# A change to a kernel

A Trainium2 kernel in Tile for eight cores. Each change is traced through the code before it is run; then its result is given, and at the end why.

## The inputs

From the reference program:

~~~python
kernel_name = 'mk_macaron_d1_jaxref_r8_93d57e'
_drawn_inputs = setup_float32
def setup_float32(seed: int=0):
    np.random.seed(seed)
    _w = jnp.asarray
    def _L0_attn_setup():
        import jax, jax.numpy as jnp
        import numpy as np
        B, L, IN_DIM = (4, 256, 128)
        H, D = (16, 64)
        OUT_DIM = 128
        key = jax.random.key(0)
        k1, k2, k3 = jax.random.split(key, 3)
        inputs = jax.random.normal(k1, (B, L, IN_DIM), dtype=jnp.float32)
        W_qkv = jax.random.normal(k2, (IN_DIM, 3 * H * D), dtype=jnp.float32) * IN_DIM ** (-0.5)
        W_out = jax.random.normal(k3, (H * D, OUT_DIM), dtype=jnp.float32) * (H * D) ** (-0.5)
        return {'inputs': inputs, 'W_qkv': W_qkv, 'W_out': W_out}
    _L0_attn_in = _L0_attn_setup()
    def _L0_ffn_setup():
        import jax, jax.numpy as jnp
        import numpy as np
        E, K = (8, 4)
        B, S, D = (4, 128, 128)
        H = D * 2 * 4 // 3
        def _swiglu(u, w1, w2, w3):
            h = jnp.einsum('...d,hd->...h', u, w1)
            v = jnp.einsum('...d,hd->...h', u, w2)
            return jnp.einsum('...h,dh->...d', jax.nn.sigmoid(h) * h * v, w3)
        key = jax.random.key(0)
        ks = jax.random.split(key, 9)
        std = 0.02
        return {'x': jax.random.normal(ks[0], (B, S, D), jnp.float32), 'Wg': jax.random.normal(ks[1], (E, D), jnp.float32) * std, 'routing_bias': jnp.zeros((E,), jnp.float32), 'W1': jax.random.normal(ks[2], (E, H, D), jnp.float32) * std, 'W2': jax.random.normal(ks[3], (E, H, D), jnp.float32) * std, 'W3': jax.random.normal(ks[4], (E, D, H), jnp.float32) * std, 'Ws1': jax.random.normal(ks[5], (H, D), jnp.float32) * std, 'Ws2': jax.random.normal(ks[6], (H, D), jnp.float32) * std, 'Ws3': jax.random.normal(ks[7], (D, H), jnp.float32) * std}
    _L0_ffn_in = _L0_ffn_setup()
    _d = {'L0_attn_inputs': _L0_attn_in['inputs'], 'L0_attn_W_qkv': _L0_attn_in['W_qkv'], 'L0_attn_W_out': _L0_attn_in['W_out'], 'L0_ffn_Wg': _L0_ffn_in['Wg'], 'L0_ffn_routing_bias': _L0_ffn_in['routing_bias'], 'L0_ffn_W1': _L0_ffn_in['W1'], 'L0_ffn_W2': _L0_ffn_in['W2'], 'L0_ffn_W3': _L0_ffn_in['W3'], 'L0_ffn_Ws1': _L0_ffn_in['Ws1'], 'L0_ffn_Ws2': _L0_ffn_in['Ws2'], 'L0_ffn_Ws3': _L0_ffn_in['Ws3']}
    _x0 = _d['L0_attn_inputs']
    _d['L0_attn_inputs'] = jax.random.normal(jax.random.fold_in(jax.random.key(0), 1), (4, 512, 128), dtype=_x0.dtype)
    del _x0
    return _d
def setup_float32(seed=0):
    import zlib
    import numpy as np
    out = dict(_drawn_inputs(seed))
    spreads = {'L0_ffn_routing_bias': (0.0, 0.8)}
    factors = {'L0_ffn_Wg': 8.0,
     'L0_ffn_W1': 8.0,
     'L0_ffn_W2': 8.0,
     'L0_ffn_W3': 8.0,
     'L0_ffn_Ws1': 6.105,
     'L0_ffn_Ws2': 6.013,
     'L0_ffn_Ws3': 6.045}
    for name, (base, spread) in spreads.items():
        noise = np.random.default_rng([zlib.crc32(name.encode()), seed]).standard_normal(out[name].shape)
        drawn = base * np.exp(spread * noise) if base else spread * noise
        out[name] = jnp.asarray(drawn.astype(out[name].dtype))
    for name, factor in factors.items():
        out[name] = (out[name] * factor).astype(out[name].dtype)
    return out
def setup_inputs():
    return {k: jnp.asarray(v).astype(jnp.bfloat16) for k, v in setup_float32(0).items()}
~~~

## The kernel

This version passes the check below. Parts that the changes do not touch are left out, as marked.

~~~python
import numpy as np
import concourse.bass as bass
import concourse.tile as tile
from concourse import mybir
from concourse.masks import make_identity
from concourse.libnrt import PhysicalAddress, get_dma_mask_from_physical
F32, BF16, I32 = mybir.dt.float32, mybir.dt.bfloat16, mybir.dt.int32
ACT = mybir.ActivationFunctionType
ALU = mybir.AluOpType
AX = mybir.AxisListType
ENG = mybir.EngineType
GROUP = [list(range(8))]
H = 341
C, CS = 115, 113
OWN = (CS, CS, C)
W2O, W3O, WP = C + 1, 2 * C + 2, 2 * C + 2 + 128
def input_shard_spec():
    every = ("core_a", "core_b", "hbm")
    return {
        "L0_attn_inputs": (("core_a", "core_b"), "hbm", None),
        "L0_attn_W_out": ("hbm", None),
        "L0_ffn_W1": (every, None, None),
        "L0_ffn_W2": (every, None, None),
        "L0_ffn_W3": (every, None, None),
    }
def mask_table():
    return np.triu(np.ones((128, 128), np.float32))
def kernel(tc, ins, outs):
    nc = tc.nc
    ins = {k: v[tuple(slice(None) for _ in v.shape)] for k, v in ins.items()}
    out = outs[0][:, :, :]
    with (
        tc.sbuf_pool(name="const", bufs=1) as const,
        tc.psum_pool(name="ps", bufs=1) as ps,
    ):
        k = Kernel()
        k.tc, k.nc, k.ins, k.out, k.const, k.ps = tc, nc, ins, out, const, ps
        k.every = [const.tile([128, 8, WP], BF16, name=f"every{c}") for c in range(3)]
        k.xrecv = [const.tile([128, 128], BF16, name=f"xrecv{t}") for t in range(2)]
        k.yrecv = [const.tile([128, 128], BF16, name=f"yrecv{t}") for t in range(2)]
        k.orecv = [const.tile([128, 8, 128], BF16, name=f"orecv{t}") for t in range(2)]
        with tc.collective(
            replica_groups=GROUP,
            shared_outs=[e[:] for e in k.every + k.xrecv + k.yrecv + k.orecv],
            sems=9,
        ) as cc:
            k.cc = cc
            k.s_w, k.s_x, k.s_y, k.s_o = cc.sems[0:3], cc.sems[3:5], cc.sems[5:7], cc.sems[7:9]
            with tc.manual_schedule(engines={ENG.PE, ENG.Activation, ENG.DVE, ENG.Pool, ENG.SP}):
                k.run()
BIAS = {'weights': -0.9, 'ln a': 8.1, 'shared': 1.8, 'gate a': 7.9, 'xw 0': 4.3, 'ffn a0': 10.9, 'xw 1': -1.9, 'ffn a1': -6.5, 'G': 4.3, 'ln b0': 1.9, 'ln b1': -6.7, 'u 0': 5.3, 'v 0': -6.0, 'u 1': -14.8, 'v 1': 0.2, 'A1 0': -5.4, 'A1 1': -1.9, 'A2 0': 3.4, 'A2 1': 1.7, 'A3 0': 7.9, 'A3 1': 10.9, 'B1 0': 8.4, 'B1 1': 6.6, 'B2 0': 5.4, 'B2 1': 1.0, 'B3 0': 5.9, 'B3 1': -1.0, 'B4 0': 6.9, 'B4 1': 6.9, 'o 0': 4.3, 'o 1': 11.5, 'ln c0': 11.2, 'ln c1': 8.7, 'gate c0': 11.7, 'ffn c0': 3.1, 'gate c1': 0.9, 'ffn c1': -0.5}
class Task:
    __slots__ = ("eng", "dur", "fn", "deps", "succ", "banks", "at", "lat", "rank", "i", "start", "end", "used", "group")
    def __init__(self, i, eng, dur, fn, banks, at, lat):
        self.i, self.eng, self.dur, self.fn, self.banks, self.at, self.lat = i, eng, dur, fn, banks, at, lat
        self.deps, self.succ, self.rank = set(), set(), None
        self.start = self.end = self.used = None
class Plan:
    LAT = {"pe": 0.19, "dve": 0.15, "act": 0.17, "pool": 0.15, "sp": 0.1}
    def __init__(self, banks):
        self.tasks, self.readers, self.writers, self.ready = [], {}, {}, {}
        self.banks, self.users, self.B = banks, {}, {}
        self.group = ""
    def arrives(self, key, at):
        self.ready[key] = at
    def add(self, eng, dur, fn, r=(), w=(), acc=(), bank=(), at=0.0, lat=None):
        t = Task(len(self.tasks), eng, dur, fn, tuple(bank), at, lat)
        t.group = self.group
        for k in r:
            t.at = max(t.at, self.ready.get(k, 0.0))
            t.deps |= set(self.writers.get(k, ()))
            self.readers.setdefault(k, []).append(t)
        for k in acc:
            t.deps |= set(self.readers.get(k, ()))
            self.writers.setdefault(k, []).append(t)
        for k in w:
            t.deps |= set(self.readers.get(k, ())) | set(self.writers.get(k, ()))
            self.writers[k], self.readers[k] = [t], []
        t.deps.discard(t)
        for b in t.banks:
            self.users.setdefault(b, []).append(t)
        self.tasks.append(t)
        return t
    def latency(self, a, b):
        if a.lat is not None:
            return a.lat
        if a.used == "pe" and b.eng == "pe":
            return 0.0
        return self.LAT[a.used]
    def rank(self):
        for t in self.tasks:
            for d in t.deps:
                d.succ.add(t)
        for t in reversed(self.tasks):
            dur = min(t.dur.values()) if isinstance(t.dur, dict) else t.dur
            lat = t.lat if t.lat is not None else 0.17
            t.rank = dur + max((n.rank + lat for n in t.succ), default=0.0)
        for t in self.tasks:
            t.rank += BIAS.get(t.group, 0.0)
    def run(self, free, heat=None):
        self.rank()
        free = dict(free)
# ... lines 103 to 105 left out
        left = {b: len(u) for b, u in self.users.items()}
# ... lines 107 to 109 left out
        while cand:
# ... lines 111 to 156 left out
            for n in t.succ:
                waiting[n] -= 1
                if not waiting[n]:
                    cand.append(n)
        assert all(t.start is not None for t in self.tasks)
# ... lines 162 to 170 left out
def dve_ps(n):
    return (64 + n) / 960
def act_ps(n):
    return 0.051 + n / 1200
def cols(n, k=1):
    return k * (n * 0.000513 + 0.003)
class Kernel:
    def pair_put(self, dst, src, sem):
        for arm in self.tc.SwitchCoreId([ENG.Pool], n=128):
            me = arm.pa.phys
            to = PhysicalAddress.from_phys(me ^ 1)
            mask = get_dma_mask_from_physical(me, me ^ 1)
            self.cc.remote_dma(dst, src, remote_sem=sem, pid=to.pnc, routing_id=to.rid, dma_engine_mask=mask)
    def f32(self, key):
        return self.plan.B[key]
    def b16(self, key):
        return self.plan.B[key][:].bitcast(BF16)
    def layernorm(self, x, xk, t, tag, rstd):
        nc, add = self.nc, self.plan.add
        st = self.sb([128, 6], F32, f"st{tag}")
# ... lines 191 to 207 left out
    def newton(self, mv, rs, tag):
        nc, add = self.nc, self.plan.add
# ... lines 210 to 218 left out
        def steps():
            g.tensor_scalar(out=rs[:].bitcast(I32), in0=z[:], scalar1=-1.0, scalar2=float(0x5F3759DF),
                            op0=ALU.mult, op1=ALU.add)
            for _ in range(2):
                g.tensor_tensor(out=q[:], in0=rs[:], in1=rs[:], op=ALU.mult)
                g.tensor_tensor(out=q[:], in0=q[:], in1=v[:], op=ALU.mult)
                g.tensor_scalar(out=q[:], in0=q[:], scalar1=-0.5, scalar2=1.5, op0=ALU.mult, op1=ALU.add)
                g.tensor_tensor(out=rs[:], in0=rs[:], in1=q[:], op=ALU.mult)
        add("pool", 2.4, steps, r=[f"nz{tag}", f"nv{tag}"], w=[f"rs{tag}"])
    def router(self, xT, xk, tag, scale, wt):
        nc, add = self.nc, self.plan.add
        n = len(xT)
        gate, top, ex, sel, th, den = (
            self.sb([128, n, 8], F32, f"{m}{tag}") for m in ("gate", "top", "ex", "sel", "th", "den"))
        tot = self.sb([128, n], F32, f"tot{tag}")
        gk = f"gp{tag}"
        def gates():
            for t in range(n):
                nc.tensor.matmul(self.f32(gk)[:, t * 8:t * 8 + 8], lhsT=xT[t], rhs=self.wgT[:], start=True, stop=True)
        def tops():
            for t in range(n):
                nc.vector.max(out=top[:, t, :], in_=gate[:, t, :])
        def k(m):
            return m + tag
        add("pe", 0.03 * n, gates, r=xk + ["wgT"], w=[gk], bank=[gk])
        add("dve", 0.085, lambda: nc.vector.tensor_tensor(
            out=gate[:], in0=self.f32(gk)[:, 0:8 * n].rearrange("p (t e) -> p t e", t=n),
            in1=self.biasb[:].unsqueeze(1).to_broadcast([128, n, 8]), op=ALU.add),
            r=[gk, "biasb"], w=[k("gate")], bank=[gk])
        add("dve", 0.077 * n, tops, r=[k("gate")], w=[k("top")])
        add("dve", 0.085, lambda: nc.vector.tensor_tensor(
            out=ex[:], in0=gate[:], in1=top[:, :, 0:1].to_broadcast([128, n, 8]), op=ALU.subtract),
            r=[k("gate"), k("top")], w=[k("ex")])
        add("dve", 0.085, lambda: nc.vector.tensor_tensor(
            out=sel[:], in0=gate[:], in1=top[:, :, 3:4].to_broadcast([128, n, 8]), op=ALU.is_ge),
            r=[k("gate"), k("top")], w=[k("sel")])
        add("act", 0.107, lambda: nc.scalar.activation(out=th[:], in_=ex[:], func=ACT.Tanh, scale=0.5),
            r=[k("ex"), "tab"], w=[k("th")])
        add("dve", 0.077, lambda: nc.vector.tensor_scalar(
            out=den[:], in0=th[:], scalar1=-1.0, scalar2=1.0, op0=ALU.mult, op1=ALU.add), r=[k("th")], w=[k("den")])
        add("dve", 0.13, lambda: nc.vector.reciprocal(out=den[:], in_=den[:]), r=[k("den")], w=[k("dinv")])
        add("dve", 0.085, lambda: nc.vector.scalar_tensor_tensor(
            out=ex[:], in0=th[:], scalar=1.0, in1=den[:], op0=ALU.add, op1=ALU.mult),
            r=[k("th"), k("dinv"), k("ex")], w=[k("e")])
        add("dve", 0.085, lambda: nc.vector.tensor_tensor(out=sel[:], in0=sel[:], in1=ex[:], op=ALU.mult),
            r=[k("sel"), k("e")], w=[k("se")])
        add("dve", 0.085, lambda: nc.vector.tensor_reduce(out=tot[:], in_=sel[:], axis=AX.X, op=ALU.add),
            r=[k("se")], w=[k("tot")])
        add("dve", 0.081, lambda: nc.vector.reciprocal(out=tot[:], in_=tot[:]), r=[k("tot")], w=[k("rtot")])
        add("dve", 0.13, lambda: nc.vector.scalar_tensor_tensor(
            out=wt[:], in0=sel[:], scalar=scale, in1=tot[:].unsqueeze(2).to_broadcast([128, n, 8]),
            op0=ALU.mult, op1=ALU.mult), r=[k("se"), k("rtot")], w=[k("w")])
    def wsl(self, e, c, lo, n, rows=128):
        return self.shared[0:rows, c, lo:lo + n] if e < 0 else self.every[c][0:rows, e, lo:lo + n]
    def wkeys(self, unit):
        return sorted({f"shared{c}" if e < 0 else f"every{c}" for e, c in unit})
    def hidden(self, tag, unit, xT, xk, rhs, rk):
        nc, add = self.nc, self.plan.add
        m = len(unit)
        n = m * 128
        s = self.sb([128, 512], BF16, f"s{tag}")
        g = self.sb([128, 512], BF16, f"g{tag}")
        def mm(key, lo, src):
            def fn():
                for i, (e, c) in enumerate(unit):
                    nc.tensor.matmul(self.f32(key)[0:C, i * 128:(i + 1) * 128], lhsT=self.wsl(e, c, lo, C), rhs=src(e),
                                     start=True, stop=True)
            return fn
        a, b = f"h1{tag}", f"h2{tag}"
        add("pe", cols(128, m), mm(a, 0, lambda e: xT), r=[xk] + self.wkeys(unit), w=[a], bank=[a])
        add("act", act_ps(n), lambda: nc.scalar.activation(
            out=s[0:C, 0:n], in_=self.f32(a)[0:C, 0:n], func=ACT.Silu), r=[a, "tab"], w=[f"s{tag}"], bank=[a])
        add("pe", cols(128, m), mm(b, W2O, rhs), r=rk + [a] + self.wkeys(unit), w=[b], bank=[b])
        add("dve", dve_ps(n), lambda: nc.vector.tensor_tensor(
            out=g[0:C, 0:n], in0=s[0:C, 0:n], in1=self.f32(b)[0:C, 0:n], op=ALU.mult),
            r=[f"s{tag}", b], w=[f"g{tag}"], bank=[b])
        return g
    def w3(self, acc, g, gk, unit, sel, last):
        def fn():
            for i in sel:
                e, c = unit[i]
                first = acc not in self.begun
                self.begun.add(acc)
                self.left[acc] -= 1
                self.nc.tensor.matmul(
                    self.f32(acc)[:, 0:128], lhsT=g[0:C, i * 128:(i + 1) * 128],
                    rhs=self.wsl(e, c, W3O, 128, C), start=first, stop=self.left[acc] == 0, skip_group_check=True)
        self.left[acc] = self.left.get(acc, 0) + len(sel)
        self.plan.add("pe", cols(128, len(sel)), fn, r=[gk] + self.wkeys([unit[i] for i in sel]), acc=[acc], bank=[acc])
    def sb(self, shape, dt, name):
        return self.const.tile(shape, dt, name=name)
    def heat(self, bank, n):
        for _ in range(n):
            self.nc.tensor.matmul(bank[:, 0:256], lhsT=self.warm[:, 0:128], rhs=self.warm[:, 0:256],
                                  start=True, stop=True)
    def run(self):
        nc, cc, ins, sb = self.nc, self.cc, self.ins, self.sb
        banks = [self.ps.tile([128, 512], F32, name=f"bank{i}") for i in range(8)]
        plan = self.plan = Plan(banks)
        add = plan.add
        self.begun, self.left = set(), {}
        nc.scalar.preload_act_table_set("natural_log_exp_and_others")
        raw1, raw3 = {}, {}
        for k in "es":
            for m in "12":
                raw1[k + m] = sb([128, 3, 128], BF16, f"raw{k}{m}")
            raw3[k] = sb([128, H], BF16, f"raw{k}3")
        mine = [sb([128, WP], BF16, f"mine{c}") for c in range(3)]
        self.shared = shared = sb([128, 3, WP], BF16, "shared")
        self.warm = sb([128, 512], BF16, "warm")
        nc.vector.memset(self.warm[:], 0.0)
# ... lines 330 to 334 left out
        def rows(w):
            return bass.AP(tensor=w.tensor, offset=w.offset, ap=[[128, C], [CS * 128, 3], [1, 128]])
        x0 = sb([128, 2, 128], BF16, "x0")
        nc.sync.dma_start(out=raw1["e1"][0:C], in_=rows(ins["L0_ffn_W1"][0]))
        nc.scalar.dma_start(out=raw1["e2"][0:C], in_=rows(ins["L0_ffn_W2"][0]))
        nc.sync.dma_start(out=raw3["e"][:], in_=ins["L0_ffn_W3"][0])
        nc.scalar.dma_start(out=x0[:], in_=ins["L0_attn_inputs"][0].rearrange("(t p) d -> p t d", t=2))
        nc.sync.dma_start(out=raw1["s1"][0:C], in_=rows(ins["L0_ffn_Ws1"]))
        nc.sync.dma_start(out=raw1["s2"][0:C], in_=rows(ins["L0_ffn_Ws2"]))
        nc.sync.dma_start(out=raw3["s"][:], in_=ins["L0_ffn_Ws3"])
        plan.arrives("rawe", 3.3)
        plan.arrives("x0", 3.4)
        plan.arrives("raws", 4.8)
        self.ident = ident = sb([128, 128], BF16, "ident")
        make_identity(nc, ident[:])
        wg = sb([8, 128], BF16, "wg")
        nc.gpsimd.dma_start(out=wg[:], in_=ins["L0_ffn_Wg"])
        self.biasb = sb([128, 8], BF16, "biasb")
        nc.gpsimd.dma_start(
            out=self.biasb[:], in_=ins["L0_ffn_routing_bias"].unsqueeze(0).to_broadcast([128, 8]))
        plan.arrives("wg", 4.8)
        plan.arrives("biasb", 5.0)
        half = nc.gpsimd.snap(nc.gpsimd.partition_id() % 2)
        halfv = nc.vector.snap(nc.vector.partition_id() % 2)
        wqkv = sb([128, 3, 512], BF16, "wqkv")
        wv = ins["L0_attn_W_qkv"].rearrange("d (t two c) -> two d t c", t=3, two=2)
        mask = sb([128, 128], BF16, "mask")
        table = nc.inline_tensor(mask_table().astype(mybir.dt.np(BF16)), name="causal_table")
        wo = sb([128, 4, 128], BF16, "wo")
        vaug = sb([128, 4, 8, 65], BF16, "vaug")
        self.wgT = sb([128, 8], BF16, "wgT")
        def prep(k, c, dst, key, engs):
            n = OWN[c]
            pk = f"pw{k}{c}"
            def turn():
                p = self.b16(pk)
                nc.tensor.transpose(p[:, 0:C], raw1[k + "1"][0:C, c, :], ident[0:C, 0:C])
                nc.tensor.transpose(p[:, W2O:W2O + C], raw1[k + "2"][0:C, c, :], ident[0:C, 0:C])
                nc.tensor.transpose(p[0:n, W3O:WP], raw3[k][:, c * CS:c * CS + n], ident[:])
            def out(e):
                copy = nc.vector.tensor_copy if e == "dve" else nc.scalar.copy
                p = self.b16(pk)
                copy(dst[:, 0:W3O].rearrange("p (m n) -> p m n", m=2)[:, :, 0:C],
                     p[:, 0:W3O].rearrange("p (m n) -> p m n", m=2)[:, :, 0:C])
                copy(dst[0:n, W3O:], p[0:n, W3O:WP])
            add("pe", 0.3, turn, r=[f"raw{k}", "ident"], w=[pk], bank=[pk])
            add(None, {e: {"dve": 0.32, "act": 0.4}[e] for e in engs}, out, r=[pk], w=[key], bank=[pk])
        incs = [0, 0, 0]
        def gather(c):
            def fn():
                incs[c] = cc.remote_dma_broadcast_einops(
                    self.every[c][:], mine[c][:], remote_sem=self.s_w[c], repeat="R p f -> S p R f")
            add("pool", 0.1, fn, r=[f"mine{c}"], w=[f"sent{c}"])
        plan.group = "weights"
# ... lines 389 to 391 left out
        def loads():
            nc.gpsimd.dma_start(out=wqkv[:], in_=wv[bass.ds(half, 1)].rearrange("o d t c -> (o d) t c"))
            nc.gpsimd.dma_start(out=mask[:], in_=table[:, :])
            nc.gpsimd.dma_start(out=wo[:], in_=ins["L0_attn_W_out"].rearrange("(c p) d -> p c d", p=128))
            nc.gpsimd.memset(vaug[:, :, :, 64:65], 1.0)
        add("pool", 2.0, loads, r=["sent0", "sent1", "sent2"], w=["loads"])
        for c in range(3):
            add("pool", 0.1, lambda c=c: cc.wait_inc(self.s_w[c], incs[c], acquire=[self.every[c][:]]),
                r=["loads"], w=[f"every{c}"], at=(6.6, 8.7, 10.8)[c])
        plan.arrives("wqkv", 13.2)
        plan.arrives("mask", 13.4)
        plan.arrives("wo", 14.2)
        plan.group = "ln a"
        xT = [sb([128, 128], BF16, f"xTa{t}") for t in range(2)]
# ... lines 406 to 410 left out
        plan.group = "shared"
# ... lines 412 to 417 left out
        plan.group = "gate a"
# ... lines 419 to 424 left out
        def scale_x(t, q):
            key = f"xb{t}{q}"
            wb = sb([128, 512], BF16, f"wb{t}{q}")
            def mm():
                for i in range(4):
                    nc.tensor.matmul(
                        self.f32(key)[:, i * 128:(i + 1) * 128],
                        lhsT=wt[:, t, q * 4 + i:q * 4 + i + 1].to_broadcast([128, 128]),
                        rhs=ident[:], start=True, stop=True)
# ... lines 434 to 455 left out
        plan.group = "G"
        wT = [sb([128, 4, 128], BF16, f"wT{m}") for m in range(2)]
        G = sb([128, 8, 128], BF16, "G")
        for m in range(2):
            def turn(m=m):
                for c in range(4):
                    nc.tensor.transpose(
                        self.b16(f"wt{m}")[:, c * 128:(c + 1) * 128], wqkv[:, m, c * 128:(c + 1) * 128], ident[:])
# ... lines 464 to 467 left out
        for a in range(2):
            def mm(a=a):
                for c in range(4):
                    nc.tensor.matmul(
                        self.f32(f"gm{a}")[:, c * 128:(c + 1) * 128], lhsT=wT[0][a * 64:(a + 1) * 64, c, :],
                        rhs=wT[1][a * 64:(a + 1) * 64, c, :], start=True, stop=True, skip_group_check=True)
# ... lines 474 to 478 left out
        xa = [sb([128, 2, 128], BF16, f"xa{t}") for t in range(2)]
        xsend = [sb([128, 128], BF16, f"xsend{t}") for t in range(2)]
        def exchange(kind, t, dst, src, sem):
            add("pool", 0.35, lambda: self.pair_put(dst, src, sem), r=[f"{kind}send{t}"], w=[f"{kind}put{t}"], lat=0.4)
            add("pool", 0.1, lambda: cc.wait_inc(sem, 16, acquire=[dst]), r=[f"{kind}put{t}"], w=[f"{kind}recv{t}"])
        for t in range(2):
            plan.group = f"ln b{t}"
# ... lines 486 to 495 left out
        uT = [sb([128, 8, 2, 128], BF16, f"uT{t}") for t in range(2)]
        onorm = [sb([128, 2, 8, 64], BF16, f"onorm{t}") for t in range(2)]
        oT = [sb([128, 4, 2, 128], BF16, f"oT{t}") for t in range(2)]
        x2 = sb([128, 2, 128], F32, "x2")
        both = {"act": act_ps(512), "dve": dve_ps(512)}
        def u_mm(t, p):
            key = f"u{t}{p}"
            def mm():
                for i in range(2):
                    nc.tensor.matmul(self.f32(key)[:, i * 256:(i + 1) * 256], lhsT=G[:, 2 * p + i, :],
                                     rhs=xa[t][:].rearrange("p s n -> p (s n)"), start=True, stop=True)
            add("pe", cols(256, 2), mm, r=[f"xa{t}", "G0", "G1"], w=[key], bank=[key])
            add(None, both, lambda e: self.copy(
                e, uT[t][:, 2 * p:2 * p + 2].rearrange("p h s n -> p (h s n)"), self.f32(key)[:]),
                r=[key], w=[f"uT{t}{p}"], bank=[key])
        def v_mm(s, t):
            key = f"v{s}{t}"
            add("pe", cols(512), lambda: nc.tensor.matmul(
                self.f32(key)[:], lhsT=xa[t][:, s, :], rhs=wqkv[:, 2, :], start=True, stop=True),
                r=[f"xa{t}", "wqkv", "loads"], w=[key], bank=[key])
            add(None, both, lambda e: self.copy(
                e, vaug[:, 2 * s + t, :, 0:64], self.f32(key)[:].rearrange("p (h f) -> p h f", h=8)),
                r=[key, "loads"], w=[f"vaug{s}{t}"], bank=[key])
        UNITS = {
# ... lines 520 to 522 left out
        WIDE = ("A1", "B1", "B2")
        MASKED = ("A1", "A2", "B2", "B4")
        def scores(kind, n):
            s, tk, tq = UNITS[kind]
            key = f"{kind}{n}"
            kv = xa[tk][:, s, :]
            P = sb([128, 512], BF16, f"P{key}")
            heads = [2 * n, 2 * n, 2 * n + 1, 2 * n + 1] if kind in WIDE else [4 * n + j for j in range(4)]
            def mm():
                if kind in WIDE:
                    for i in range(2):
                        nc.tensor.matmul(self.f32(key)[:, i * 256:(i + 1) * 256], lhsT=kv,
                                         rhs=uT[tq][:, 2 * n + i, :, :], start=True, stop=True)
                else:
                    nc.tensor.matmul(self.f32(key)[:], lhsT=kv, rhs=uT[tq][:, 4 * n:4 * n + 4, 1, :],
                                     start=True, stop=True)
            add("pe", cols(512), mm, r=[f"xa{tk}"] + sorted({f"uT{tq}{h // 2}" for h in heads}), w=[key], bank=[key])
            add("act", act_ps(512), lambda: nc.scalar.activation(
                out=P[:], in_=self.f32(key)[:], func=ACT.Exp, scale=0.125), r=[key, "tab"], w=[f"P{key}"], bank=[key])
            if kind in MASKED:
                step = 2 if kind in WIDE else 1
                d = P[:].rearrange("p (j n) -> p j n", n=128)[:, 0:4:step, :]
                m = mask[:].unsqueeze(1).to_broadcast([128, 4 // step, 128])
                add(None, {"dve": 0.2, "pool": 0.63} if step == 2 else {"dve": 0.335},
                    lambda e: (nc.vector if e == "dve" else nc.gpsimd).tensor_tensor(out=d, in0=d, in1=m, op=ALU.mult),
                    r=[f"P{key}", "mask", "loads"], w=[f"P{key}m"])
            pk = f"P{key}m" if kind in MASKED else f"P{key}"
            for half_ in range(2):
                pair = heads[2 * half_] // 2
                js = range(4) if kind in WIDE else range(2 * half_, 2 * half_ + 2)
                if kind in WIDE and half_:
                    break
                okey = f"o{tq}{pair}"
                def pv(js=js, okey=okey):
                    for j in js:
                        h, sq = heads[j], (j % 2 if kind in WIDE else 1)
                        o = self.f32(okey)[:, 0:260].rearrange("p (i s f) -> p i s f", i=2, s=2)
                        first = okey not in self.begun
                        self.begun.add(okey)
                        nc.tensor.matmul(
                            o[:, h % 2, sq, :], lhsT=P[:, j * 128:(j + 1) * 128], rhs=vaug[:, 2 * s + tk, h, :],
                            start=first, stop=True, skip_group_check=True)
                add("pe", 0.066 * len(js), pv, r=[pk, f"vaug{s}{tk}"], acc=[okey], bank=[okey])
        def norm(t, p):
            okey = f"o{t}{p}"
            r = sb([128, 2, 2], F32, f"r{t}{p}")
            def o():
                return self.f32(okey)[:, 0:260].rearrange("p (i s f) -> p i s f", i=2, s=2)
            add("dve", 0.09, lambda: nc.vector.reciprocal(out=r[:], in_=o()[:, :, :, 64]),
                r=[okey], w=[f"r{t}{p}"], bank=[okey])
            add("dve", 0.335, lambda: nc.vector.tensor_tensor(
                out=onorm[t][:, :, 2 * p:2 * p + 2, :].rearrange("p s h f -> p h s f"), in0=o()[:, :, :, 0:64],
                in1=r[:].unsqueeze(3).to_broadcast([128, 2, 2, 64]), op=ALU.mult),
                r=[okey, f"r{t}{p}"], w=[f"on{t}{p}"], bank=[okey])
        def o_turn(t, g):
            key = f"ot{t}{g}"
            def mm():
                for c in range(2):
                    for s in range(2):
                        j = c * 2 + s
                        nc.tensor.transpose(
                            self.b16(key)[:, j * 128:(j + 1) * 128],
                            onorm[t][:, s, 4 * g + 2 * c:4 * g + 2 * c + 2, :].rearrange("p h f -> p (h f)"), ident[:])
            add("pe", cols(128, 4), mm, r=[f"on{t}{2 * g}", f"on{t}{2 * g + 1}"], w=[key], bank=[key])
            add(None, {"act": act_ps(512), "dve": 0.33}, lambda e: self.copy(
                e, oT[t][:, 2 * g:2 * g + 2].rearrange("p c s n -> p (c s n)"), self.b16(key)[:, 0:512]),
                r=[key], w=[f"oT{t}{g}"], bank=[key])
        ysend = [sb([128, 128], BF16, f"ysend{t}") for t in range(2)]
        x1y = [sb([128, 128], F32, f"x1y{t}") for t in range(2)]
        def project(t):
            key = f"y{t}"
            def mm(g):
                for c in (2 * g, 2 * g + 1):
                    for s in range(2):
                        nc.tensor.matmul(
                            self.f32(key)[:, s * 128:(s + 1) * 128], lhsT=oT[t][:, c, s, :], rhs=wo[:, c, :],
                            start=(c == 0 and s == 0), stop=(c == 3), skip_group_check=True)
            add("pe", cols(128, 4), lambda: mm(0), r=[f"oT{t}0", "wo", "loads"], w=[f"ya{t}"], bank=[key])
            add("pe", cols(128, 4), lambda: mm(1), r=[f"oT{t}1", f"ya{t}"], w=[key], bank=[key])
            add("dve", 0.2, lambda: nc.vector.tensor_copy(
                ysend[t][:], self.f32(key)[:, bass.ds(128 - halfv * 128, 128)]),
                r=[key], w=[f"ysend{t}"], bank=[key])
            exchange("y", t, self.yrecv[t][:], ysend[t][:], self.s_y[t])
            add("dve", 0.2, lambda: nc.vector.tensor_tensor(
                out=x1y[t][:], in0=self.f32(key)[:, bass.ds(halfv * 128, 128)], in1=x1[:, t, :], op=ALU.add),
                r=[key, f"x1{t}"], w=[f"x1y{t}"], bank=[key])
            add("dve", 0.2, lambda: nc.vector.tensor_tensor(
                out=x2[:, t, :], in0=x1y[t][:], in1=self.yrecv[t][:], op=ALU.add),
                r=[f"x1y{t}", f"yrecv{t}"], w=[f"x2{t}"])
        for t in range(2):
            plan.group = f"u {t}"
            for p in range(4):
                u_mm(t, p)
            plan.group = f"v {t}"
            for s in range(2):
                v_mm(s, t)
        for kind in UNITS:
            for n in range(4 if kind in WIDE else 2):
                plan.group = f"{kind} {n // 2 if kind in WIDE else n}"
                scores(kind, n)
        for t in range(2):
            plan.group = f"o {t}"
            for p in range(4):
                norm(t, p)
            for g in range(2):
                o_turn(t, g)
            project(t)
        xT2 = [sb([128, 128], BF16, f"xTc{t}") for t in range(2)]
        w2 = [sb([128, 1, 8], F32, f"wtc{t}") for t in range(2)]
        for t in range(2):
            plan.group = f"ln c{t}"
            self.layernorm(x2, f"x2{t}", t, f"c{t}", "act" if t == 0 else "pool")
            add("dve", 0.13, lambda t=t: nc.vector.tensor_copy(xT2[t][:], self.b16(f"ltc{t}")[:, 0:128]),
                r=[f"ltc{t}"], w=[f"xTc{t}"], bank=[f"ltc{t}"])
            if t == 0:
                add("act", 1.283, lambda: nc.scalar.preload_act_table_set("silu_and_others"), w=["tab"])
        chunks = [(e, c) for e in range(-1, 8) for c in range(3)]
        units = [chunks[i:i + 4] for i in range(0, 27, 4)]
        ysum = sb([128, 2, 128], F32, "ysum")
        ypool = sb([128, 2, 128], F32, "ypool")
        xo = [sb([128, 128], BF16, f"xo{t}") for t in range(2)]
        def finish(t, e):
            acc = f"accc{t}{e}"
            w = w2[t][:, 0, e:e + 1]
            wk = f"wc{t}"
            if e < 0:
                add("dve", 0.2, lambda: nc.vector.scalar_tensor_tensor(
                    out=ysum[:, t, :], in0=self.f32(acc)[:, 0:128], scalar=0.5, in1=x2[:, t, :],
                    op0=ALU.mult, op1=ALU.add), r=[acc, f"x2{t}"], w=[f"ysum{t}"], bank=[acc])
            elif e < 5:
                wy = ypool[:, t, :] if e == 0 else sb([128, 128], F32, f"wy{t}{e}")[:]
                yk = f"ypool{t}" if e == 0 else f"wy{t}{e}"
                add("act", 0.25, lambda: nc.scalar.activation(
                    out=wy, in_=self.f32(acc)[:, 0:128], func=ACT.Copy, scale=w), r=[acc, wk], w=[yk], bank=[acc])
                if e:
                    add("pool", 0.35, lambda: nc.gpsimd.tensor_tensor(
                        out=ypool[:, t, :], in0=ypool[:, t, :], in1=wy, op=ALU.add), r=[yk], w=[f"ypool{t}"])
            else:
                if e == 7:
                    add("dve", 0.2, lambda: nc.vector.tensor_tensor(
                        out=ysum[:, t, :], in0=ysum[:, t, :], in1=ypool[:, t, :], op=ALU.add),
                        r=[f"ypool{t}"], w=[f"ysum{t}"])
                add("dve", 0.26, lambda: nc.vector.scalar_tensor_tensor(
                    out=xo[t][:] if e == 7 else ysum[:, t, :], in0=self.f32(acc)[:, 0:128], scalar=w,
                    in1=ysum[:, t, :], op0=ALU.mult, op1=ALU.add),
                    r=[acc, wk], w=[f"ysum{t}"] + ([f"xo{t}"] if e == 7 else []), bank=[acc])
        for t in range(2):
            plan.group = f"gate c{t}"
            self.router([xT2[t][:]], [f"xTc{t}"], f"c{t}", 0.5, w2[t])
            for u, unit in enumerate(units):
                plan.group = f"ffn c{t}"
                tag = f"c{t}{u}"
                g = self.hidden(tag, unit, xT2[t][:], f"xTc{t}", lambda e, t=t: xT2[t][:], [f"xTc{t}"])
                for e in sorted({e for e, _ in unit}):
                    sel = [i for i, (e_, _) in enumerate(unit) if e_ == e]
                    self.w3(f"accc{t}{e}", g, f"g{tag}", unit, sel, False)
            for e in range(-1, 8):
                finish(t, e)
            self.output(t, xo[t])
        plan.run({"pe": 0.4, "dve": 1.0, "act": 1.7, "pool": 3.4, "sp": 5.0}, self.heat)
    def copy(self, e, dst, src):
        (self.nc.scalar.copy if e == "act" else self.nc.vector.tensor_copy)(dst, src)
    def output(self, t, xo):
        nc, cc, add = self.nc, self.cc, self.plan.add
        dst = self.orecv[t]
        incs = []
        add("pool", 0.1, lambda: incs.append(cc.remote_dma_broadcast_einops(
            dst[:], xo[:], remote_sem=self.s_o[t], repeat="R p f -> S p R f")), r=[f"xo{t}"], w=[f"oput{t}"], lat=1.4)
        add("pool", 0.1, lambda: cc.wait_inc(self.s_o[t], incs[0], acquire=[dst[:]]), r=[f"oput{t}"], w=[f"orecv{t}"])
        ov = self.out.rearrange("g (two t p) d -> t p (g two) d", two=2, t=2)[t]
        add("sp", 0.7, lambda: nc.sync.dma_start(out=ov[:, 0:4, :], in_=dst[:, 0:4, :]), r=[f"orecv{t}"], w=[f"od{t}"])
        add("act", 0.1, lambda: nc.scalar.dma_start(out=ov[:, 4:8, :], in_=dst[:, 4:8, :]), r=[f"orecv{t}"], w=[f"oe{t}"])
~~~

## The check

Each version is built for the chip and then run in the instruction-level simulator with its race detector on. The run must end, and the outputs must be finite and agree with the reference within bounds. A version can fail by a data race, a semaphore race, a deadlock, NaN or inf, wrong values, a read of memory that it has not written, or a refusal by the build. The simulator fills memory that was never written with NaN and refuses most reads of bytes that still belong to an earlier tile. Tile gives a tile its slot at its first write; tiles of one tag take their slots in the order in which the code first writes them, while other ready work may be reordered; a deadlock over slots is found when the kernel is built.

## Change 1, to the kernel above

~~~diff
--- before.py
+++ after.py
@@ -25,6 +25,13 @@
     }
 def mask_table():
     return np.triu(np.ones((128, 128), np.float32))
+def far_table():
+    q = np.arange(128)[:, None, None]
+    own = np.arange(4)[None, :, None] * 128
+    t, s, n = np.meshgrid(np.arange(2), np.arange(2), np.arange(128), indexing="ij")
+    kv = ((2 * s + t) * 128 + n).reshape(1, 1, 512)
+    return np.where(kv <= own + q, 0.0, -1e30).astype(np.float32)
+SUMS = (1e-20, 1e20)
 def kernel(tc, ins, outs):
     nc = tc.nc
     ins = {k: v[tuple(slice(None) for _ in v.shape)] for k, v in ins.items()}
@@ -34,18 +41,23 @@
         tc.psum_pool(name="ps", bufs=1) as ps,
     ):
         k = Kernel()
+        k.tiles = {}
         k.tc, k.nc, k.ins, k.out, k.const, k.ps = tc, nc, ins, out, const, ps
         k.every = [const.tile([128, 8, WP], BF16, name=f"every{c}") for c in range(3)]
         k.xrecv = [const.tile([128, 128], BF16, name=f"xrecv{t}") for t in range(2)]
         k.yrecv = [const.tile([128, 128], BF16, name=f"yrecv{t}") for t in range(2)]
         k.orecv = [const.tile([128, 8, 128], BF16, name=f"orecv{t}") for t in range(2)]
+        k.badrecv = const.tile([128, 8, 2], BF16, name="badrecv")
+        k.yall = [const.tile([128, 8, 128], BF16, name=f"yall{t}") for t in range(2)]
+        k.oagain = [const.tile([128, 8, 128], BF16, name=f"oagain{t}") for t in range(2)]
         with tc.collective(
             replica_groups=GROUP,
-            shared_outs=[e[:] for e in k.every + k.xrecv + k.yrecv + k.orecv],
-            sems=9,
+            shared_outs=[e[:] for e in k.every + k.xrecv + k.yrecv + k.orecv + [k.badrecv] + k.yall + k.oagain],
+            sems=14,
         ) as cc:
             k.cc = cc
             k.s_w, k.s_x, k.s_y, k.s_o = cc.sems[0:3], cc.sems[3:5], cc.sems[5:7], cc.sems[7:9]
+            k.s_bad, k.s_yall, k.s_oagain = cc.sems[9], cc.sems[10:12], cc.sems[12:14]
             with tc.manual_schedule(engines={ENG.PE, ENG.Activation, ENG.DVE, ENG.Pool, ENG.SP}):
                 k.run()
 BIAS = {'weights': -0.9, 'ln a': 8.1, 'shared': 1.8, 'gate a': 7.9, 'xw 0': 4.3, 'ffn a0': 10.9, 'xw 1': -1.9, 'ffn a1': -6.5, 'G': 4.3, 'ln b0': 1.9, 'ln b1': -6.7, 'u 0': 5.3, 'v 0': -6.0, 'u 1': -14.8, 'v 1': 0.2, 'A1 0': -5.4, 'A1 1': -1.9, 'A2 0': 3.4, 'A2 1': 1.7, 'A3 0': 7.9, 'A3 1': 10.9, 'B1 0': 8.4, 'B1 1': 6.6, 'B2 0': 5.4, 'B2 1': 1.0, 'B3 0': 5.9, 'B3 1': -1.0, 'B4 0': 6.9, 'B4 1': 6.9, 'o 0': 4.3, 'o 1': 11.5, 'ln c0': 11.2, 'ln c1': 8.7, 'gate c0': 11.7, 'ffn c0': 3.1, 'gate c1': 0.9, 'ffn c1': -0.5}
@@ -285,7 +297,7 @@
                                      start=True, stop=True)
             return fn
         a, b = f"h1{tag}", f"h2{tag}"
-        add("pe", cols(128, m), mm(a, 0, lambda e: xT), r=[xk] + self.wkeys(unit), w=[a], bank=[a])
+        add("pe", cols(128, m), mm(a, 0, lambda e: xT), r=[xk] + rk[1:] + self.wkeys(unit), w=[a], bank=[a])
         add("act", act_ps(n), lambda: nc.scalar.activation(
             out=s[0:C, 0:n], in_=self.f32(a)[0:C, 0:n], func=ACT.Silu), r=[a, "tab"], w=[f"s{tag}"], bank=[a])
         add("pe", cols(128, m), mm(b, W2O, rhs), r=rk + [a] + self.wkeys(unit), w=[b], bank=[b])
@@ -306,7 +318,9 @@
         self.left[acc] = self.left.get(acc, 0) + len(sel)
         self.plan.add("pe", cols(128, len(sel)), fn, r=[gk] + self.wkeys([unit[i] for i in sel]), acc=[acc], bank=[acc])
     def sb(self, shape, dt, name):
-        return self.const.tile(shape, dt, name=name)
+        if name not in self.tiles:
+            self.tiles[name] = self.const.tile(shape, dt, name=name)
+        return self.tiles[name]
     def heat(self, bank, n):
         for _ in range(n):
             self.nc.tensor.matmul(bank[:, 0:256], lhsT=self.warm[:, 0:128], rhs=self.warm[:, 0:256],
@@ -315,8 +329,9 @@
         nc, cc, ins, sb = self.nc, self.cc, self.ins, self.sb
         banks = [self.ps.tile([128, 512], F32, name=f"bank{i}") for i in range(8)]
         plan = self.plan = Plan(banks)
-        add = plan.add
         self.begun, self.left = set(), {}
+        def add(*a, **kw):
+            return self.plan.add(*a, **kw)
         nc.scalar.preload_act_table_set("natural_log_exp_and_others")
         raw1, raw3 = {}, {}
         for k in "es":
@@ -355,7 +370,11 @@
         plan.arrives("wg", 4.8)
         plan.arrives("biasb", 5.0)
         half = nc.gpsimd.snap(nc.gpsimd.partition_id() % 2)
-        halfv = nc.vector.snap(nc.vector.partition_id() % 2)
+        pidv = nc.vector.partition_id()
+        halfv = nc.vector.snap(pidv % 2)
+        other = pidv // 2 * 2 + (1 - halfv)
+        ones = sb([128, 128], BF16, "ones")
+        nc.vector.memset(ones[:], 1.0)
         wqkv = sb([128, 3, 512], BF16, "wqkv")
         wv = ins["L0_attn_W_qkv"].rearrange("d (t two c) -> two d t c", t=3, two=2)
         mask = sb([128, 128], BF16, "mask")
@@ -563,16 +582,17 @@
                             o[:, h % 2, sq, :], lhsT=P[:, j * 128:(j + 1) * 128], rhs=vaug[:, 2 * s + tk, h, :],
                             start=first, stop=True, skip_group_check=True)
                 add("pe", 0.066 * len(js), pv, r=[pk, f"vaug{s}{tk}"], acc=[okey], bank=[okey])
+        rall = sb([128, 2, 4, 4], F32, "rall")
         def norm(t, p):
             okey = f"o{t}{p}"
-            r = sb([128, 2, 2], F32, f"r{t}{p}")
+            r = rall[:, t, p, :].rearrange("p (i s) -> p i s", i=2)
             def o():
                 return self.f32(okey)[:, 0:260].rearrange("p (i s f) -> p i s f", i=2, s=2)
-            add("dve", 0.09, lambda: nc.vector.reciprocal(out=r[:], in_=o()[:, :, :, 64]),
+            add("dve", 0.09, lambda: nc.vector.reciprocal(out=r, in_=o()[:, :, :, 64]),
                 r=[okey], w=[f"r{t}{p}"], bank=[okey])
             add("dve", 0.335, lambda: nc.vector.tensor_tensor(
                 out=onorm[t][:, :, 2 * p:2 * p + 2, :].rearrange("p s h f -> p h s f"), in0=o()[:, :, :, 0:64],
-                in1=r[:].unsqueeze(3).to_broadcast([128, 2, 2, 64]), op=ALU.mult),
+                in1=r.unsqueeze(3).to_broadcast([128, 2, 2, 64]), op=ALU.mult),
                 r=[okey, f"r{t}{p}"], w=[f"on{t}{p}"], bank=[okey])
         def o_turn(t, g):
             key = f"ot{t}{g}"
@@ -589,7 +609,14 @@
                 r=[key], w=[f"oT{t}{g}"], bank=[key])
         ysend = [sb([128, 128], BF16, f"ysend{t}") for t in range(2)]
         x1y = [sb([128, 128], F32, f"x1y{t}") for t in range(2)]
-        def project(t):
+        def exchange_all(t):
+            incs = []
+            add("pool", 0.3, lambda: incs.append(cc.remote_dma_broadcast_einops(
+                self.yall[t][:], ysend[t][:], remote_sem=self.s_yall[t], repeat="R p f -> S p R f")),
+                r=[f"ysend{t}"], w=[f"yput{t}"], lat=1.4)
+            add("pool", 0.1, lambda: cc.wait_inc(self.s_yall[t], incs[0], acquire=[self.yall[t][:]]),
+                r=[f"yput{t}"], w=[f"yrecv{t}"])
+        def project(t, safe):
             key = f"y{t}"
             def mm(g):
                 for c in (2 * g, 2 * g + 1):
@@ -602,12 +629,16 @@
             add("dve", 0.2, lambda: nc.vector.tensor_copy(
                 ysend[t][:], self.f32(key)[:, bass.ds(128 - halfv * 128, 128)]),
                 r=[key], w=[f"ysend{t}"], bank=[key])
-            exchange("y", t, self.yrecv[t][:], ysend[t][:], self.s_y[t])
+            if safe:
+                exchange_all(t)
+            else:
+                exchange("y", t, self.yrecv[t][:], ysend[t][:], self.s_y[t])
+            yr = self.yall[t][:, bass.ds(other, 1), :].rearrange("p o n -> p (o n)") if safe else self.yrecv[t][:]
             add("dve", 0.2, lambda: nc.vector.tensor_tensor(
                 out=x1y[t][:], in0=self.f32(key)[:, bass.ds(halfv * 128, 128)], in1=x1[:, t, :], op=ALU.add),
                 r=[key, f"x1{t}"], w=[f"x1y{t}"], bank=[key])
             add("dve", 0.2, lambda: nc.vector.tensor_tensor(
-                out=x2[:, t, :], in0=x1y[t][:], in1=self.yrecv[t][:], op=ALU.add),
+                out=x2[:, t, :], in0=x1y[t][:], in1=yr, op=ALU.add),
                 r=[f"x1y{t}", f"yrecv{t}"], w=[f"x2{t}"])
         for t in range(2):
             plan.group = f"u {t}"
@@ -624,9 +655,109 @@
             plan.group = f"o {t}"
             for p in range(4):
                 norm(t, p)
+        plan.group = "check"
+        bad = self.check(rall, ones)
+        self.attention_end(o_turn, project, x2, False)
+        plan.run({"pe": 0.4, "dve": 1.0, "act": 1.7, "pool": 3.4, "sp": 5.0}, self.heat)
+        n_bad = nc.values_load(bad[0:1, 0:1], min_val=0, max_val=1)
+        with self.tc.If(n_bad > 0):
+            self.plan = Plan(banks)
+            self.begun, self.left = set(), {}
+            add("act", 1.283, lambda: nc.scalar.preload_act_table_set("natural_log_exp_and_others"), w=["tab"])
+            self.safe_attention(xa, uT, vaug, onorm)
+            self.attention_end(o_turn, project, x2, True)
+            self.plan.run(dict.fromkeys(("pe", "dve", "act", "pool", "sp"), 0.0))
+    def check(self, rall, ones):
+        nc, cc, sb, add = self.nc, self.cc, self.sb, self.plan.add
+        lim = sb([128, 32], F32, "lim")
+        off = sb([128, 32], BF16, "off")
+        badsend = sb([128, 2], BF16, "badsend")
+        top = sb([1, 1], F32, "badtop")
+        bad = sb([1, 1], I32, "bad")
+        rv = rall[:].rearrange("p t q j -> p (t q j)")
+        add("pool", 0.3, lambda: nc.gpsimd.tensor_scalar(
+            out=lim[:], in0=rv, scalar1=SUMS[0], scalar2=SUMS[1], op0=ALU.max, op1=ALU.min),
+            r=[f"r{t}{p}" for t in range(2) for p in range(4)], w=["lim"])
+        add("dve", 0.1, lambda: nc.vector.tensor_tensor(out=off[:], in0=lim[:], in1=rv, op=ALU.not_equal),
+            r=["lim"], w=["off"])
+        add("pe", 0.06, lambda: nc.tensor.matmul(
+            self.f32("bad")[:, 0:32], lhsT=ones[:], rhs=off[:], start=True, stop=True),
+            r=["off"], w=["badsum"], bank=["bad"])
+        add("dve", 0.1, lambda: nc.vector.tensor_reduce(
+            out=badsend[:, 0:1], in_=self.f32("bad")[:, 0:32], op=ALU.max, axis=AX.X),
+            r=["badsum"], w=["badsend"], bank=["bad"])
+        incs = []
+        add("pool", 0.1, lambda: incs.append(cc.remote_dma_broadcast_einops(
+            self.badrecv[:], badsend[:], remote_sem=self.s_bad, repeat="R p f -> S p R f")),
+            r=["badsend"], w=["badput"], lat=1.4)
+        add("pool", 0.1, lambda: cc.wait_inc(self.s_bad, incs[0], acquire=[self.badrecv[:]]),
+            r=["badput"], w=["badrecv"])
+        add("dve", 0.1, lambda: nc.vector.tensor_reduce(
+            out=top[:], in_=self.badrecv[0:1, :, 0], op=ALU.max, axis=AX.X), r=["badrecv"], w=["badtop"])
+        add("dve", 0.07, lambda: nc.vector.tensor_scalar(
+            out=bad[:], in0=top[:], scalar1=0.0, scalar2=None, op0=ALU.is_gt), r=["badtop"], w=["bad"])
+        return bad
+    def safe_attention(self, xa, uT, vaug, onorm):
+        nc, sb, add = self.nc, self.sb, self.plan.add
+        neg = sb([128, 4, 512], BF16, "neg")
+        table = nc.inline_tensor(far_table().astype(mybir.dt.np(BF16)), name="far_table")
+        add("sp", 1.0, lambda: nc.sync.dma_start(out=neg[:], in_=table[:, :, :]), w=["neg"])
+        S = [sb([128, 512], F32, f"safeS{i}") for i in range(2)]
+        P = [sb([128, 512], BF16, f"safeP{i}") for i in range(2)]
+        PT = [sb([128, 4, 128], BF16, f"safePT{i}") for i in range(2)]
+        top = [sb([128, 1], F32, f"safetop{i}") for i in range(2)]
+        r = [sb([128, 1], F32, f"safer{i}") for i in range(2)]
+        def one(t, s, h, i):
+            n = 2 * s + t
+            ok, tk, ov = f"sS{t}{s}{h}", f"sT{t}{s}{h}", f"sO{t}{s}{h}"
+            def scores():
+                for tk_ in range(2):
+                    nc.tensor.matmul(
+                        self.f32(ok)[:, tk_ * 256:(tk_ + 1) * 256], lhsT=uT[t][:, h, s, :],
+                        rhs=xa[tk_][:].rearrange("p s n -> p (s n)"), start=True, stop=True)
+            def turn():
+                for j in range(4):
+                    nc.tensor.transpose(self.b16(tk)[:, j * 128:(j + 1) * 128], P[i][:, j * 128:(j + 1) * 128], self.ident[:])
+            def pv():
+                for j in range(4):
+                    nc.tensor.matmul(self.f32(ov)[:, 0:65], lhsT=PT[i][:, j, :], rhs=vaug[:, 2 * (j % 2) + j // 2, h, :],
+                                     start=j == 0, stop=j == 3)
+            add("pe", 0.3, scores, w=[ok, f"turn{i}"], bank=[ok])
+            add("dve", 0.6, lambda: nc.vector.tensor_tensor(
+                out=S[i][:], in0=self.f32(ok)[:], in1=neg[:, n, :], op=ALU.add), r=[ok, "neg"], w=[f"S{i}"], bank=[ok])
+            add("dve", 0.6, lambda: nc.vector.tensor_reduce(out=top[i][:], in_=S[i][:], op=ALU.max, axis=AX.X),
+                r=[f"S{i}"], w=[f"top{i}"])
+            add("dve", 0.1, lambda: nc.vector.tensor_scalar(
+                out=top[i][:], in0=top[i][:], scalar1=-0.125, scalar2=None, op0=ALU.mult),
+                r=[f"top{i}"], w=[f"top{i}"])
+            add("act", 0.5, lambda: nc.scalar.activation(
+                out=P[i][:], in_=S[i][:], func=ACT.Exp, bias=top[i][:], scale=0.125),
+                r=[f"S{i}", f"top{i}", "tab"], w=[f"P{i}"])
+            add("pe", 0.4, turn, r=[f"P{i}"], w=[tk], bank=[tk])
+            add("act", 0.5, lambda: nc.scalar.copy(PT[i][:].rearrange("p j n -> p (j n)"), self.b16(tk)[:, 0:512]),
+                r=[tk], w=[f"PT{i}"], bank=[tk])
+            add("pe", 0.3, pv, r=[f"PT{i}"], w=[ov], bank=[ov])
+            add("dve", 0.1, lambda: nc.vector.reciprocal(out=r[i][:], in_=self.f32(ov)[:, 64:65]),
+                r=[ov], w=[f"r{i}"], bank=[ov])
+            add("dve", 0.2, lambda: nc.vector.tensor_scalar(
+                out=onorm[t][:, s, h, :], in0=self.f32(ov)[:, 0:64], scalar1=r[i][:], scalar2=None, op0=ALU.mult),
+                r=[ov, f"r{i}", f"turn{i}"], w=[f"on{t}{h // 2}{h}{s}"], bank=[ov])
+        i = 0
+        for t in range(2):
+            for h in range(8):
+                for s in range(2):
+                    one(t, s, h, i % 2)
+                    i += 1
+            for p in range(4):
+                add("dve", 0.1, lambda: None, r=[f"on{t}{p}{2 * p + a}{s}" for a in range(2) for s in range(2)],
+                    w=[f"on{t}{p}"])
+    def attention_end(self, o_turn, project, x2, safe):
+        nc, sb, add, plan = self.nc, self.sb, self.plan.add, self.plan
+        for t in range(2):
+            plan.group = f"o {t}"
             for g in range(2):
                 o_turn(t, g)
-            project(t)
+            project(t, safe)
         xT2 = [sb([128, 128], BF16, f"xTc{t}") for t in range(2)]
         w2 = [sb([128, 1, 8], F32, f"wtc{t}") for t in range(2)]
         for t in range(2):
@@ -668,27 +799,28 @@
                     r=[acc, wk], w=[f"ysum{t}"] + ([f"xo{t}"] if e == 7 else []), bank=[acc])
         for t in range(2):
             plan.group = f"gate c{t}"
-            self.router([xT2[t][:]], [f"xTc{t}"], f"c{t}", 0.5, w2[t])
+            after = [] if not safe else ["xo0"] if t else [f"on1{p}" for p in range(4)]
+            self.router([xT2[t][:]], [f"xTc{t}"] + after, f"c{t}", 0.5, w2[t])
             for u, unit in enumerate(units):
                 plan.group = f"ffn c{t}"
                 tag = f"c{t}{u}"
-                g = self.hidden(tag, unit, xT2[t][:], f"xTc{t}", lambda e, t=t: xT2[t][:], [f"xTc{t}"])
+                g = self.hidden(tag, unit, xT2[t][:], f"xTc{t}", lambda e, t=t: xT2[t][:], [f"xTc{t}"] + after)
+                after = [f"g{tag}"] if safe else []
                 for e in sorted({e for e, _ in unit}):
                     sel = [i for i, (e_, _) in enumerate(unit) if e_ == e]
                     self.w3(f"accc{t}{e}", g, f"g{tag}", unit, sel, False)
             for e in range(-1, 8):
                 finish(t, e)
-            self.output(t, xo[t])
-        plan.run({"pe": 0.4, "dve": 1.0, "act": 1.7, "pool": 3.4, "sp": 5.0}, self.heat)
+            self.output(t, xo[t], *((self.oagain, self.s_oagain) if safe else (self.orecv, self.s_o)))
     def copy(self, e, dst, src):
         (self.nc.scalar.copy if e == "act" else self.nc.vector.tensor_copy)(dst, src)
-    def output(self, t, xo):
+    def output(self, t, xo, recv, sem):
         nc, cc, add = self.nc, self.cc, self.plan.add
-        dst = self.orecv[t]
+        dst = recv[t]
         incs = []
         add("pool", 0.1, lambda: incs.append(cc.remote_dma_broadcast_einops(
-            dst[:], xo[:], remote_sem=self.s_o[t], repeat="R p f -> S p R f")), r=[f"xo{t}"], w=[f"oput{t}"], lat=1.4)
-        add("pool", 0.1, lambda: cc.wait_inc(self.s_o[t], incs[0], acquire=[dst[:]]), r=[f"oput{t}"], w=[f"orecv{t}"])
+            dst[:], xo[:], remote_sem=sem[t], repeat="R p f -> S p R f")), r=[f"xo{t}"], w=[f"oput{t}"], lat=1.4)
+        add("pool", 0.1, lambda: cc.wait_inc(sem[t], incs[0], acquire=[dst[:]]), r=[f"oput{t}"], w=[f"orecv{t}"])
         ov = self.out.rearrange("g (two t p) d -> t p (g two) d", two=2, t=2)[t]
         add("sp", 0.7, lambda: nc.sync.dma_start(out=ov[:, 0:4, :], in_=dst[:, 0:4, :]), r=[f"orecv{t}"], w=[f"od{t}"])
         add("act", 0.1, lambda: nc.scalar.dma_start(out=ov[:, 4:8, :], in_=dst[:, 4:8, :]), r=[f"orecv{t}"], w=[f"oe{t}"])
~~~

### Trace

1. The hunks, in order.
 - `far_table`, `SUMS`: a host table [128, 4, 512] and two limits.
 - `kernel`: a `tiles` dictionary; shared tiles `badrecv` [128, 8, 2], `yall` and `oagain` (two each of [128, 8, 128]); 14 semaphores in place of 9.
 - `hidden`: the first matmul also reads the keys `rk[1:]`.
 - `sb`: returns the existing tile for a repeated name.
 - `run`: `add` looks up `self.plan` at each call; `pidv`, `other`, `ones`.
 - `norm`: the reciprocals go into slices of `rall` [128, 2, 4, 4].
 - `exchange_all`, `project(t, safe)`: a second exchange over eight cores.
 - End of `run`: `check`, `attention_end`, `plan.run`, then `values_load` and a conditional second plan.
 - `check`: `lim`, `off`, `badsend`, `badtop`, `bad`, PSUM key `bad`, semaphore `s_bad`.
 - `safe_attention`: `neg`, double S, P, PT, `safetop`, `safer`, and PSUM keys sS, sT, sO.
 - `attention_end`, `output`: the former tail, callable twice with separate receive tiles and semaphores.

2. Semaphores. The old slices are 0:3, 3:5, 5:7, 7:9. The new ones are 9, 10:12, 12:14, which makes 14 distinct. `s_bad` has one broadcast and one `wait_inc(self.s_bad, incs[0], ...)`. The fallback's output uses `s_oagain`, not `s_o`. Do two waits share an increment? No: each semaphore has one sender task per core and one wait.

3. `hidden`. For the FFN tail in the main plan, `rk` is `[f"xTc{t}"] + after`, with `after = []`, so `rk[1:]` is empty and the first matmul is unchanged. The first FFN's callers are left out; an extra read key there can add dependencies on writers already registered. No operand changes.

4. `sb` cache. Can a repeated name now merge two tiles that must differ? Printed names: router `gatec0`, `topc0`, `exc0`; hidden `sc00`, `gc00`; scores `PA10`; fallback `safeP0`, `safetop0`, `safer0`; check `badtop`, `lim`, `off`. None repeats except through the second `attention_end`, where reuse is intended and the shape is equal. Names in the left-out parts cannot be compared.

5. `norm`. `rall[:, t, p, :]` is [128, 4], split into i=2, s=2. For t=0,p=0 it is elements 0:4, for t=0,p=3 elements 12:16, for t=1,p=3 elements 28:32. The 32 elements are all written by eight reciprocals. The multiply reads the same slice under `r{t}{p}`. `check` reads all 32 under the eight keys, so nothing is missing and nothing overlaps.

6. `check`, operand by operand.
 - Pool `tensor_scalar` reads `rv` and writes `lim`, both in SBUF: the Trainium skill's rule that GPSIMD cannot touch PSUM is kept.
 - DVE `not_equal` reads `lim` and `rv`, gives 0 or 1, and writes `off` [128, 32] bf16 completely.
 - The matmul has `ones` [128, 128] and `off`, both bf16 and written. The output is 32 columns of one bank, and the reduce reads only those 32.
 - The reduce is `out=badsend[:, 0:1]` with `op=ALU.max`. Is bf16 output low-precision accumulation? A maximum selects a count and adds nothing; on good data the count is zero. How the builder treats the narrow output is not visible.

7. `badsend` needs a closer look. It is declared `badsend = sb([128, 2], BF16, "badsend")`, four bytes per partition. The only write in the printed code is `out=badsend[:, 0:1]`, bytes 0 and 1. The send is `self.badrecv[:], badsend[:], remote_sem=self.s_bad`, all two columns of all 128 partitions. Who writes column 1? No memset names it, `sb` creates the tile without writing, and the name occurs only inside `check`. So bytes 2 and 3 of every partition are read by the broadcast without ever being written. The order is right (`r=["badsend"]`); the extent is not.

8. Does the later consumer excuse it? `in_=self.badrecv[0:1, :, 0]` reads only column 0, eight values, all delivered. The fill value therefore does not reach `bad`. That protects the value, but the DMA has still read the unwritten column. A comparable case is `mine[c][:]`: `prep` writes `[:, :, 0:C]` of runs of 116, leaving columns 115 and 231, and only the first n rows of the last 128 columns. Lines 330 to 334, left out, stand where these could be initialised. Rows 113 and 114 must be zero there, since `w3` contracts 115 rows and the chunks overlap by two. That comparison neither excuses nor condemns `badsend`.

9. The branch decision. For the given inputs the softmax sums are of ordinary size: projected scores times 0.125, exponentiated without a maximum. The reciprocals should sit between 1e-20 and 1e20, so `lim` equals `rv`, `off` is 0, `top` is 0 and `bad` is 0. All cores receive the same eight flags, so all would decide alike. `values_load` comes after the main plan's writes to `bad`, within the declared range 0 to 1.

10. The fallback must still build. `far_table` broadcasts (128,1,1), (1,4,1), (1,1,512) to (128, 4, 512), matching `neg`. Scores write 2×256 columns, a full bank of 512. PV writes 65 columns. The key-block order `2 * (j % 2) + j // 2` gives 0, 2, 1, 3, matching columns t=0:s=0,1 and t=1:s=0,1. Slot i is protected by `w=[ok, f"turn{i}"]` against the earlier `on` task reading `turn{i}`. Index `other` ranges over 0 to 7 in `yall`'s eight slots.

11. The second plan's banks: attention holds at most two units of three keys. The FFN tail waits through `on1{p}`, then each unit through `g{tag}`. `self.begun` and `self.left` are reset only after the first plan has emitted its work. No circular wait appears in these lines; the allocator itself is left out.

12. Main-path tail. With `safe` false, `project` uses the former pair exchange and `output` the former tiles. The closure `add` resolves to the first plan until that plan has run. Pool's order is the same on all cores, so sends and waits pair up. No wrong value is found.

13. Weighing. Synchronisation, indices and arithmetic close. The remaining definite defect is the broadcast of `badsend[:]` after only column 0 was written; it lies on the always-executed path and on every schedule, before the branch. Whether a DMA that merely transports the fill is refused is the main uncertainty. By the stated check, a read of memory not written is a failure, so the forecast is an unwritten read at that broadcast.

Verdict before the run: it reads memory that it has not written, or goes out of bounds (chance of passing: 40 in 100).

### Result

The version read memory that it had not written, or went out of bounds.

~~~text
concourse.bass_interp.WorkerFailure: Worker process crashed during simulation: 1 (exit code 1), 2 (exit code 1), 3 (exit code 1), 4 (exit code 1)
Worker 1 raised RuntimeError: Attempt to read data for sbuf tensor badsend_279 (id: 147) accessed memory that's partially uninitialized
(The other workers' errors are in this exception's `raised`, and on stderr.)
~~~

## Trying a fix

Steps 7 and 13 hold. The message's `badsend_279` is the [128, 2] bf16 tile of `check`. "Partially uninitialized" fits one column written of two: 2 of 4 bytes per partition before the broadcast. A repair can write column 1; one memset keeps the transfer's shape.

~~~diff
--- before.py
+++ after.py
@@ -673,4 +673,5 @@
         off = sb([128, 32], BF16, "off")
         badsend = sb([128, 2], BF16, "badsend")
+        nc.vector.memset(badsend[:], 0.0)
         top = sb([1, 1], F32, "badtop")
         bad = sb([1, 1], I32, "bad")
~~~

The memset is emitted before `plan.run` emits the reduce and the broadcast, so all four bytes per partition are written, and the later reduce on the same engine replaces column 0 only. It adds one small DVE instruction and no tile. The remaining risk is a fault that the crash hid: `values_load`, the conditional arm with its own broadcasts and semaphores, or the counts at its join. That risk is considerable but unproven. Chance of passing: 66 in 100.

The patched version passed the check.

The run confirms that initialising both columns clears the refusal, and that nothing it hid failed the check; the patched version was not run on a chip. The patch cures the fault: the bytes sent are now written. The memset and the reduce share the Vector engine, so no wait on another engine is added and no part of the change is given up. Sending one column into a one-column `badrecv` would be another place to mend, but it was not run. The pass does not show that the conditional arm was executed.

## Why change 1 failed

The deciding rule is that, for a send like this one, SBUF memory must be written before it is read, though the DMA only transports it. It comes from the statement of the check. Before the change these lines did not exist: there was no `check` task and no flag to send.

On a chip (not run) the stray column would land in `badrecv[:, :, 1]`, which `self.badrecv[0:1, :, 0]` never reads. By the code only the checker objects.

The trace in hindsight. The forecast of the trace was right. Steps 7 and 8 hold and decided it.

The result settles the doubt of step 13, whether a DMA that merely moves the bytes is refused: it is. Step 6's doubt about the narrow bf16 output of the maximum is settled for the build and the check, since the patched version keeps that reduce and passes.

Steps 3, 4, 8 and 11 touched left-out lines and said so. Step 9 estimated the softmax sums without computing them, and the verdict did not rest on that. The trace named no second fault, and the run of the patched version showed none.

To carry over. When a change adds a small tile that is sent whole to other cores, compare the declared shape with the slice its writer fills; a receiver that ignores the rest does not excuse the send's read.
